# A change to a kernel

A Trainium2 kernel in raw Bass. Each change is traced through the code before it is run; then its result is given, and at the end why.

## The inputs

From the reference program:

~~~python
kernel_name = 'mk_gnn_resnorm_d1_gnn_r8_349c8b'
_drawn_inputs = setup_inputs
def setup_inputs(seed: int=0):
    np.random.seed(seed)
    _w = jnp.asarray
    def _rec_inputs():
        import jax
        import jax.numpy as jnp
        _gk = jax.random.key(seed)
        x = -0.0005121 + 1.001 * jax.random.normal(jax.random.fold_in(_gk, 1), (12500, 32), jnp.float32)
        src = jax.random.randint(jax.random.fold_in(_gk, 2), (200000,), 0, 12500, jnp.int32)
        dst = jax.random.randint(jax.random.fold_in(_gk, 3), (200000,), 0, 12500, jnp.int32)
        _o = jnp.argsort(dst, stable=True)
        src = src[_o]
        dst = dst[_o]
        edge_attr_4 = 0.000398945 + 1.00003 * jax.random.normal(jax.random.fold_in(_gk, 11), (200000, 4), jnp.float32)
        return (x, src, dst, edge_attr_4)
    x, src, dst, edge_attr_4 = _rec_inputs()
    def _L0_gnn_setup():
        import jax, jax.numpy as jnp
        import numpy as np
        N_NODES = 12500
        N_EDGES = 200000
        IN_DIM = 32
        HID = 64
        OUT_DIM = 32
        EDGE_DIM = 4
        key = jax.random.key(seed)
        ks = jax.random.split(key, 12)
        x = jax.random.normal(ks[0], (N_NODES, IN_DIM), dtype=jnp.float32)
        edge_index = jax.random.randint(ks[1], (2, N_EDGES), 0, N_NODES, dtype=jnp.int32)
        edge_attr = jax.random.normal(ks[2], (N_EDGES, EDGE_DIM), dtype=jnp.float32)
        def lin(k, fan_in, fan_out):
            kw, kb = jax.random.split(k)
            bound = 1.0 / np.sqrt(fan_in)
            W = jax.random.uniform(kw, (fan_in, fan_out), minval=-bound, maxval=bound, dtype=jnp.float32)
            b = jax.random.uniform(kb, (fan_out,), minval=-bound, maxval=bound, dtype=jnp.float32)
            return (W, b)
        W1, b1 = lin(ks[3], 2 * IN_DIM, HID)
        W2, b2 = lin(ks[4], HID, 2 * HID)
        W3, b3 = lin(ks[5], 2 * HID, HID)
        W4, b4 = lin(ks[6], HID, OUT_DIM)
        return {'x': x, 'edge_index': edge_index, 'edge_attr': edge_attr, 'W1': W1, 'b1': b1, 'W2': W2, 'b2': b2, 'W3': W3, 'b3': b3, 'W4': W4, 'b4': b4}
    _L0_gnn_all = _L0_gnn_setup()
    _L0_gnn_in = {k: v for k, v in _L0_gnn_all.items() if k in ('W1', 'b1', 'W2', 'b2', 'W3', 'b3', 'W4', 'b4')}
    del _L0_gnn_all
    return {'x': x, 'src': src, 'dst': dst, 'edge_attr_4': edge_attr_4, 'L0_gnn_W1': _L0_gnn_in['W1'], 'L0_gnn_b1': _L0_gnn_in['b1'], 'L0_gnn_W2': _L0_gnn_in['W2'], 'L0_gnn_b2': _L0_gnn_in['b2'], 'L0_gnn_W3': _L0_gnn_in['W3'], 'L0_gnn_b3': _L0_gnn_in['b3'], 'L0_gnn_W4': _L0_gnn_in['W4'], 'L0_gnn_b4': _L0_gnn_in['b4']}
def setup_inputs(seed=0):
    import zlib
    import numpy as np
    out = dict(_drawn_inputs(seed))
    spreads = {}
    factors = {'L0_gnn_W1': 2.815, 'L0_gnn_b1': 8.0, 'L0_gnn_b2': 5.433, 'L0_gnn_b3': 2.688}
    for name, (base, spread) in spreads.items():
        noise = np.random.default_rng([zlib.crc32(name.encode()), seed]).standard_normal(out[name].shape)
        drawn = base * np.exp(spread * noise) if base else spread * noise
        out[name] = jnp.asarray(drawn.astype(out[name].dtype))
    for name, factor in factors.items():
        out[name] = (out[name] * factor).astype(out[name].dtype)
    return out
~~~

## The kernel

This version passes the check below. Parts that the changes do not touch are left out, as marked.

~~~python
import concourse.bass as bass
from concourse import mybir
from contextlib import ExitStack
F32 = mybir.dt.float32
BF16 = mybir.dt.bfloat16
I32 = mybir.dt.int32
ALU = mybir.AluOpType
ACT = mybir.ActivationFunctionType
AX = mybir.AxisListType
N, E = 12500, 200000
D, H1, H2, H3 = 32, 64, 128, 64
O = 32
P = 128
EPS = 1e-5
T = P
J = 4
GE = J * T
G = -(-E // GE)
TILES = G * J
FULL = E // T
HALF = E - FULL * T
BLK = TILES // P
REST = TILES - BLK * P
# ... lines 24 to 36 stand in the diff
    with ctx:
        def sb(name, shape, dt):
# ... lines 39 to 79 stand in the diff
        x_nat = sb("x_nat", [NP, NC * D], F32)
# ... lines 81 to 91 stand in the diff
        h1 = sb("h1", [P, 2, GE], F32)
        h2 = sb("h2", [H2, 2, GE], F32)
        h3 = sb("h3", [P, 2, J, H3 + 1], F32)
        def last(v):
# ... lines 96 to 110 stand in the diff
        p_xc = ps[0:2 * D, 1, :]
        p_h1 = ps[:, 2, :]
        p_h2 = ps[:, 3, :]
# ... lines 114 to 144 stand in the diff
        def rows_of(v):
            return (v[0:BLK * P * T].rearrange("(b p e) -> p b e", p=P, e=T),
                    v[BLK * P * T:FULL * T].rearrange("(p e) -> p e", e=T))
        def end_of_pass(eng, off):
            eng.sem_inc(s_arrive, 1)
            eng.wait_ge(s_open, off + WIN)
        def normalise(pool, n):
# ... lines 152 to 159 stand in the diff
            act.wait_ge(s_var, n + 1)
            nc.scalar.activation(std[:, c0:c0 + w], var[:, c0:c0 + w], ACT.Sqrt, bias=eps[:, 0:1],
                                 scale=1.0 / O).then_inc(s_std, 1)
        def variance(dve, n):
            c0, w = CHUNKS[n]
            dve.wait_ge(s_sq, n + 1)
            nc.vector.tensor_reduce(var[:, c0:c0 + w], zq[:, c0:c0 + w, :], AX.X, ALU.add).then_inc(s_var, 1)
        def inverse(dve, n):
            c0, w = CHUNKS[n]
            dve.wait_ge(s_std, n + 1)
# ... lines 170 to 185 stand in the diff
            sp.dma_start(w1sub[D:2 * D, :], W1[D:2 * D, :]).then_inc(s_w, 16)
            sp.dma_start(w2s[0:H1, :], W2).then_inc(s_w, 16)
# ... lines 188 to 214 stand in the diff
                if not (isinstance(g, int) and g < R):
                    sp.wait_ge(s_px, g - R + 1)
                col = g if isinstance(g, int) else bass.ds(g, 1)
                col = base_i[0:1, g:g + 1] if isinstance(g, int) else base_i[0:1, col]
# ... lines 219 to 225 stand in the diff
                with sp.Fori(1, LOOPS) as i:
                    for u in range(R):
                        load(i * R + u, u)
                for g in range(LOOPS * R, G):
                    load(g, g % R)
                sp.wait_ge(s_acc, G)
                sp.wait_ge(s_arrive, 4)
                for s in per_pass:
                    sp.sem_clear(s)
# ... lines 235 to 307 stand in the diff
                return isinstance(g, int) and g < n
            def relu1(g, v):
                act.wait_ge(s_l1, g + 1)
                if not static_below(g, 2):
                    act.wait_ge(s_l2, g - 1)
                nc.scalar.activation(h1[0:H1, v, :], p_h1[0:H1, :], ACT.Relu, bias=b1s[:, 0:1]).then_inc(s_r1, 1)
            def relu2(g, v):
                act.wait_ge(s_l2, g + 1)
                if not static_below(g, 2):
                    act.wait_ge(s_l3, g - 1)
                nc.scalar.activation(h2[:, v, :], p_h2, ACT.Relu, bias=b2s[:, 0:1]).then_inc(s_r2, 1)
            def relu3(g, v):
                act.wait_ge(s_l3, g + 1)
# ... lines 321 to 324 left out
            def step(s, u, last=False):
                first = isinstance(s, int) and s == 0
                if not first:
                    relu2(s - 1, (u - 1) % 2)
                if not last:
                    relu1(s, u % 2)
                if not first:
                    relu3(s - 1, (u - 1) % 2)
            with act.Fori(0, end, WIN) as off:
# ... lines 334 to 337 left out
                        step(i * R + u, u)
                for s in range(LOOPS * R, G + 1):
                    step(s, s % R, last=s == G)
# ... lines 341 to 347 stand in the diff
            root(act, len(CHUNKS) - 1)
# ... lines 349 to 385 stand in the diff
                for j in range(J):
                    nc.tensor.transpose(p_xc[0:D, j * T:(j + 1) * T], xj[:, u, j, :], ident)
                nc.tensor.matmul(p_xc[D:2 * D, :], xwin[:, u, :], pick[:, v, :], start=True, stop=True).then_inc(s_px, 1)
            def layer1(g, v):
                pe.wait_ge(s_xc, g + 1)
                if not static_below(g, 1):
                    pe.wait_ge(s_r1, g)
                nc.tensor.matmul(p_h1, w1cat[:, :], xcat[:, v, :], start=True, stop=True).then_inc(s_l1, 1)
# ... lines 394 to 398 left out
            def layer3(g, v):
# ... lines 400 to 402 left out
                for j in range(J):
                    part = p_h3[:, j * H3:(j + 1) * H3]
                    nc.tensor.matmul(part, ones3[:, :], b3m[:, :], start=True, stop=False)
                    last = nc.tensor.matmul(part, h2[:, v, j * T:(j + 1) * T], w3s[:, :], start=False, stop=True)
                last.then_inc(s_l3, 1)
            def sum_window(g, v):
                pe.wait_ge(s_r3, g + 1)
                pe.wait_ge(s_oh, g + 1)
                if not static_below(g, 1):
                    pe.wait_ge(s_acc, g)
# ... lines 413 to 422 stand in the diff
                    layer2(s - 1, (u - 1) % 2)
# ... lines 424 to 441 stand in the diff
                    last = nc.tensor.matmul(ps[0:NP, n, c * (O + 1):(c + 1) * (O + 1)],
                                            sums[:, c0 + c:N:NC], w4s[:, :], start=True, stop=True)
                last.then_inc(s_fin, 1)
# ... lines 445 to 490 stand in the diff
            link(nc.vector.tensor_copy(b3p[:, 1, :], b3r[:, 0, :]))
            link(nc.vector.tensor_tensor(b3p[:, 2, :], b3r[:, 0, :], b3p[:, 1, :], ALU.subtract))
            link(nc.vector.tensor_scalar(b3r[:, 0, :], b3p[:, 0, :], cst[0:3, C_MASK:C_MASK + 1], None, ALU.mult))
            link(nc.vector.scalar_tensor_tensor(b3r[:, 1, :], b3p[:, 1, :], cst[0:3, C_MASK + 1:C_MASK + 2], b3r[:, 0, :],
# ... lines 495 to 527 stand in the diff
            def build_pick(g, v):
                dve.wait_ge(s_pd, g + 1)
                if not static_below(g, 2):
                    dve.wait_ge(s_px, g - 1)
                nc.vector.tensor_scalar(pick[:, v, :], p_dst, neg_base[0:K3, at(g)], node_off[0:K3, 0:1], ALU.add,
                                        ALU.is_equal).then_inc(s_pick, 1)
            def copy_x(g, v):
                dve.wait_ge(s_px, g + 1)
                if not static_below(g, 2):
                    dve.wait_ge(s_l1, g - 1)
                nc.vector.tensor_copy(xcat[0:2 * D, v, :], p_xc).then_inc(s_xc, 1)
            def add_sums(g):
                dve.wait_ge(s_agg, g + 1)
# ... lines 541 to 547 stand in the diff
                    dve.wait_ge(s_agg, g - 1)
                nc.vector.tensor_tensor(onehot[:, v, :, :], p_iota.rearrange("p (j w) -> p j w", j=J),
                                        dst_rel[:, at(g), :].rearrange("p a j -> p (a j)").unsqueeze(2)
                                        .to_broadcast([P, J, WIN]), ALU.is_equal).then_inc(s_oh, 1)
            def step(s, u):
# ... lines 553 to 560 stand in the diff
                    build_onehot(s, u % 2)
                if not static or s + 1 < G:
                    build_pick(s + 1, (u + 1) % 2)
            with dve.Fori(0, end, WIN) as off:
# ... lines 565 to 572 left out
                dve.wait_ge(s_acc, G)
                nc.vector.tensor_scalar(base_f[:, :], base_f[:, :], float(WIN), float(N), ALU.add, ALU.min).then_inc(s_acc, 1)
                dve.wait_ge(s_acc, G + 1)
                nc.vector.tensor_copy(base_i[:, :], base_f[:, :]).then_inc(s_acc, 1)
                nc.vector.tensor_scalar(node_off[:, :], node_off[:, :], float(WIN), None, ALU.add).then_inc(s_acc, 1)
# ... lines 578 to 603 stand in the diff
def kernel(**inputs):
    import numpy as _np
# ... lines 606 to 614 left out
    c = _np.zeros((P, C_END), _np.float32)
    c[:, C_ID:C_ID + P] = _np.eye(P)
# ... lines 617 to 624 stand in the diff
    build(nc, *args)
    r = _run(nc, [arrays], core_ids=[0])
    return r.results[0]["out_0"]
~~~

## The check

Each version is built for the chip and then run in the instruction-level simulator with its race detector on. The run must end, and the outputs must be finite and agree with the reference within bounds. A version can fail by a data race, a semaphore race, a deadlock, NaN or inf, wrong values, a read of memory that it has not written, or a refusal by the build. The simulator fills memory that was never written with NaN and refuses most reads of bytes that still belong to an earlier tile. The race detector takes semaphore waits and drains, with what follows from them, as order. Queue order serves between TensorE's matmuls and transposes, except in the row-tile case below; on another engine it does not order a compute instruction's write after an earlier compute instruction's read, whatever the distance. It also counts as data races, when nothing orders them, two engines on one PSUM bank and 32-partition quadrant, reads included; two matmuls from different row tiles of one tiling mode into one bank and quadrant; and two Pool instructions in which different Q7 cores both read or both write the same 16 partitions, the cores being counted from each operand's start partition. A wait on an engine's compute instruction covers its earlier compute instructions. Most reads of SBUF or PSUM bytes last written under another tensor's name are refused, padding included.

## Change 1, to the kernel above

~~~diff
--- before.py
+++ after.py
@@ -24,13 +24,14 @@
 WIN = P // 3
 K3 = 3 * WIN
 NPAD = N + WIN
-R = 4
+R = 6
 LOOPS = (G - R) // R
 NP = 125
 NC = N // NP
 CH = 15
 CHUNKS = [(c, min(CH, NC - c)) for c in range(0, NC, CH)]
-C_ID, C_IOTA, C_PMOD, C_MASK, C_DIG, C_END = 0, P, P + J * WIN, P + J * WIN + 1, P + J * WIN + 4, P + J * WIN + 4 + K3
+XH = 2
+C_ID, C_IOTA, C_PMOD, C_MASK, C_END = 0, P, P + J * WIN, P + J * WIN + 1, P + J * WIN + 4
 def build(nc, x, src, dst, W1, b1, W2, b2, W3, b3, W4, b4, consts, out):
     assert HALF * 2 == T and FULL == TILES - 2 and NP * NC == N
     ctx = ExitStack()
@@ -39,41 +40,40 @@
             return ctx.enter_context(nc.sbuf_tensor(name, shape, dt))
         def sem(name):
             return ctx.enter_context(nc.semaphore(name))
+        assert N < 2 ** 16
         x_parts = nc.dram_tensor("x_parts", (3, NPAD, D), BF16, kind="Internal").ap()
-        dst_digits = nc.dram_tensor("dst_digits", (2, TILES * T), BF16, kind="Internal").ap()
+        dst_parts = nc.dram_tensor("dst_parts", (2, TILES * T), BF16, kind="Internal").ap()
         cst = sb("cst", [P, C_END], F32)
         ident = cst[:, C_ID:C_ID + P]
-        digit_w = sb("digit_w", [2, K3], BF16)
+        ones2 = sb("ones2", [2, K3], BF16)
+        zero = sb("zero", [P, 1], F32)
         ones3 = sb("ones3", [3, P], BF16)
         node_off = sb("node_off", [P, 1], F32)
         w1cat = sb("w1cat", [P, P], F32)
         w1sub = sb("w1sub", [2 * D, H1], F32)
         w2s = sb("w2s", [P, H2], F32)
         w3s = sb("w3s", [H2, H3], F32)
-        w4s = sb("w4s", [H3 + 1, O + 1], F32)
+        w4s = sb("w4s", [P, O + 1], F32)
+        w4mean = sb("w4mean", [H3 + 1, 1], F32)
         b1s = sb("b1s", [H1, 1], F32)
         b2s = sb("b2s", [H2, 1], F32)
         b3s = sb("b3s", [3, H3], F32)
         b3r = sb("b3r", [3, 2, H3], F32)
         b3p = sb("b3p", [3, 3, H3], BF16)
         b3m = sb("b3m", [3, H3], BF16)
-        src_i = sb("src_i", [P, BLK + 1, T], I32)
-        dst_i = sb("dst_i", [P, BLK + 1, T], I32)
+        edge_i = sb("edge_i", [P, 2, BLK + 1, T], I32)
+        src_i, dst_i = edge_i[:, 0, :, :], edge_i[:, 1, :, :]
         edge_f = sb("edge_f", [P, 2, BLK + 1, T], F32)
         src_f, dst_f = edge_f[:, 0, :, :], edge_f[:, 1, :, :]
-        dig_i = sb("dig_i", [P, 2, BLK + 1, T], I32)
-        dig_b = sb("dig_b", [P, 2, BLK + 1, T], BF16)
+        dst_b = sb("dst_b", [P, 2, BLK + 1, T], BF16)
         tile_min = sb("tile_min", [P, BLK + 1], F32)
-        tile_max = sb("tile_max", [P, BLK + 1], F32)
-        diag = sb("diag", [P, 2, BLK + 1, T], F32)
-        diag_min, diag_max = diag[:, 0, :, :], diag[:, 1, :, :]
+        diag = sb("diag", [P, BLK + 1, T], F32)
         ones = sb("ones", [P, P], F32)
         src_t = sb("src_t", [P, TILES], I32)
-        dst_t = sb("dst_t", [P, TILES], F32)
-        dst_rel = dst_t[:, :].rearrange("p (g j) -> p g j", j=J)
+        dst_rel = sb("dst_rel", [P, G, J], F32)
         neg_base = sb("neg_base", [P, G], F32)
-        span = sb("span", [P, G], F32)
-        widest = sb("widest", [P, 1], F32)
+        farthest = sb("farthest", [P, 1], F32)
+        widest = sb("widest", [1, 1], F32)
         passes_end = sb("passes_end", [1, 1], I32)
         base_f = sb("base_f", [1, G], F32)
         base_i = sb("base_i", [1, G], I32)
@@ -81,11 +81,11 @@
         x_res = sb("x_res", [NP, NC * D], F32)
         x_p = sb("x_p", [NP, 3, NC * D], BF16)
         zpad = sb("zpad", [WIN, 3, D], BF16)
-        sums = sb("sums", [H3 + 1, NPAD], F32)
+        sums = sb("sums", [P, NPAD], F32)
         idx = sb("idx", [P, R, J], I32)
         xj = sb("xj", [P, R, J, D], F32)
         xwin = sb("xwin", [K3, R, D], BF16)
-        dig = sb("dig", [2, R, GE], BF16)
+        dstw = sb("dstw", [2, R, GE], BF16)
         pick = sb("pick", [K3, 2, GE], BF16)
         onehot = sb("onehot", [P, 2, J, WIN], F32)
         xcat = sb("xcat", [P, 2, GE], F32)
@@ -96,15 +96,14 @@
             return v[:, 0:NC * O].rearrange("p (c f) -> p c f", f=O)
         cnt = sb("cnt", [NP, NC], F32)
         rcnt = sb("rcnt", [NP, NC], F32)
-        z = last(x_res[:, :])
+        xc = last(x_res[:, :])
         zc = last(edge_f[0:NP, :, :, :].rearrange("p a b e -> p (a b e)"))
-        zq = last(dig_i[0:NP, :, :, :].rearrange("p a b e -> p (a b e)").bitcast(F32))
-        mean = sb("mean", [NP, NC], F32)
+        zq = last(edge_i[0:NP, :, :, :].rearrange("p a b e -> p (a b e)").bitcast(F32))
+        xmean = sb("xmean", [NP, NC], F32)
         var = sb("var", [NP, NC], F32)
         std = sb("std", [NP, NC], F32)
         rstd = sb("rstd", [NP, NC], F32)
         eps = sb("eps", [NP, 1], F32)
-        y = last(diag[0:NP, :, :, :].rearrange("p a b e -> p (a b e)"))
         ps = ctx.enter_context(nc.psum_tensor("ps", [P, 8, 512], F32))
         psf = ps[:, :, :].rearrange("p b n -> p (b n)")
         p_dst = ps[0:K3, 0, :]
@@ -114,31 +113,36 @@
         p_h3 = ps[:, 4, 0:J * H3]
         p_agg = ps[0:H3 + 1, 5, 0:WIN]
         p_iota = ps[:, 6, 0:J * WIN]
-        s_src, s_dst, s_cst = sem("src_in"), sem("dst_in"), sem("cst_in")
+        p_lo, p_hi = psf[:, 0:TILES], psf[:, 2048:2048 + TILES]
+        p_far = ps[0:1, 0, 0:P]
+        s_first, s_src, s_dst, s_cst = sem("first_indices_in"), sem("src_in"), sem("dst_in"), sem("cst_in")
         s_x, s_w = sem("x_in"), sem("weights_in")
         s_srcf, s_dstf = sem("src_as_float"), sem("dst_as_float")
-        s_srcT, s_dstT, s_dstTc, s_idx = sem("src_transposed"), sem("dst_transposed"), sem("dst_columns"), sem("indices")
-        s_diag, s_minb, s_maxb, s_base = sem("diagonals"), sem("tile_min_spread"), sem("tile_max_spread"), sem("bases")
-        s_digi, s_digb, s_digst = sem("digits_int"), sem("digits_bf16"), sem("digits_stored")
-        s_hi, s_mid, s_parts, s_xpst = sem("x_hi"), sem("x_mid"), sem("x_parts_ready"), sem("x_parts_stored")
-        s_res1, s_res2 = sem("x_minus_hi"), sem("x_minus_hi_mid")
-        s_wz = sem("zero_rows_set")
-        s_set, s_w4z = sem("constants_set"), sem("w4_zeroed")
+        s_srcT, s_dstT, s_idx = sem("src_transposed"), sem("dst_transposed"), sem("indices")
+        s_diag, s_minb, s_far, s_farT = sem("diagonals"), sem("minima_spread"), sem("farthest"), sem("farthest_as_row")
+        s_base = sem("bases")
+        s_dhi, s_dlo, s_dst_st = sem("dst_part0"), sem("dst_part1"), sem("dst_parts_stored")
+        s_hi, s_mid, s_lo, s_xst = sem("x_part0"), sem("x_part1"), sem("x_part2"), sem("x_parts_stored")
+        s_res = sem("x_minus_part0")
+        s_ones, s_zero, s_wz, s_set, s_w4z = (sem("ones_set"), sem("zero_set"), sem("zero_rows_set"), sem("pads_set"),
+                                              sem("w4_zeroed"))
+        s_sum0, s_ready = sem("sums_zeroed"), sem("weights_ready")
         s_vc = sem("vector_chain")
-        s_fin, s_rc, s_z, s_zc, s_sq, s_var, s_std, s_rstd, s_y, s_out = (
-            sem("final_product"), sem("z_free"), sem("z_ready"), sem("z_centred"), sem("z_squared"), sem("var_ready"),
-            sem("std_ready"), sem("rstd_ready"), sem("y_ready"), sem("out_stored"))
+        s_fin, s_z, s_sq, s_var, s_std, s_rstd, s_y, s_out = (
+            sem("final_product"), sem("z_ready"), sem("z_squared"), sem("var_ready"), sem("std_ready"),
+            sem("rstd_ready"), sem("y_ready"), sem("out_stored"))
         s_gath = [sem(f"gathered{u}") for u in range(R)]
         s_xwin = [sem(f"window_in{u}") for u in range(R)]
-        s_dig = [sem(f"digits_in{u}") for u in range(R)]
+        s_dwin = [sem(f"dst_row_in{u}") for u in range(R)]
         s_pd, s_px, s_l1, s_l2, s_l3, s_agg = (sem("dst_spread"), sem("x_in_psum"), sem("layer1"), sem("layer2"),
                                                sem("layer3"), sem("window_summed"))
         s_stage = sem("indices_staged")
+        s_stage0 = sem("first_pair_staged")
         s_begun = sem("gathers_begun")
         s_pick, s_oh, s_xc, s_acc = sem("pick_built"), sem("onehot_built"), sem("x_copied"), sem("sums_added")
         s_r1, s_r2, s_r3 = sem("relu1"), sem("relu2"), sem("relu3")
         s_arrive = sem("pass_arrived")
-        per_pass = [*s_gath, *s_xwin, *s_dig, s_pd, s_px, s_l1, s_l2, s_l3, s_agg, s_stage, s_begun, s_pick, s_oh, s_xc, s_acc,
+        per_pass = [*s_gath, *s_xwin, *s_dwin, s_pd, s_px, s_l1, s_l2, s_l3, s_agg, s_stage, s_stage0, s_begun, s_pick, s_oh, s_xc, s_acc,
                     s_r1, s_r2, s_r3, s_arrive]
         s_open = sem("pass_open")
         block = ctx.enter_context(nc.Block())
@@ -152,8 +156,7 @@
             c0, w = CHUNKS[n]
             at = slice(c0, c0 + w)
             pool.wait_ge(s_rstd, n + 1)
-            pool.wait_ge(s_zc, n + 1)
-            nc.gpsimd.tensor_tensor(y[:, at, :], zc[:, at, :], rstd[:, at].unsqueeze(2).to_broadcast([NP, w, O]),
+            nc.gpsimd.tensor_tensor(zc[:, at, :], zc[:, at, :], rstd[:, at].unsqueeze(2).to_broadcast([NP, w, O]),
                                     ALU.mult).then_inc(s_y, 1)
         def root(act, n):
             c0, w = CHUNKS[n]
@@ -170,16 +173,17 @@
             nc.vector.reciprocal(rstd[:, c0:c0 + w], std[:, c0:c0 + w]).then_inc(s_rstd, 1)
         @block.sync
         def _(sp):
-            for v, t, s in ((src, src_i, s_src), (dst, dst_i, s_dst)):
+            def load_edges(v, t, s):
                 full, rest = rows_of(v)
-                half = v[FULL * T:E].rearrange("(a e) -> a e", a=1)
                 sp.dma_start(t[:, 0:BLK, :], full).then_inc(s, 16)
                 sp.dma_start(t[0:REST - 2, BLK, :], rest).then_inc(s, 16)
-                for k in (REST - 2, REST - 1):
-                    for h in (0, HALF):
-                        sp.dma_start(t[k:k + 1, BLK, h:h + HALF], half).then_inc(s, 16)
-                if v is src:
-                    sp.dma_start(cst[:, :], consts).then_inc(s_cst, 16)
+                for h in (0, HALF):
+                    sp.dma_start(t[REST - 2:REST, BLK, h:h + HALF],
+                                 v[FULL * T:E].unsqueeze(0).to_broadcast([2, HALF])).then_inc(s, 16)
+            with nc.allow_non_contiguous_dma("four-byte runs, of two groups only"):
+                sp.dma_start(idx[:, 0:2, :], src[0:2 * GE].rearrange("(g j e) -> e g j", j=J, e=T)).then_inc(s_first, 16)
+            load_edges(dst, dst_i, s_dst)
+            load_edges(src, src_i, s_src)
             sp.wait_ge(s_wz, 1)
             sp.dma_start(w1cat[0:D, 0:H1], W1[D:2 * D, :]).then_inc(s_w, 16)
             sp.dma_start(w1cat[D:2 * D, 0:H1], W1[0:D, :]).then_inc(s_w, 16)
@@ -188,27 +192,25 @@
             sp.dma_start(w3s[:, :], W3).then_inc(s_w, 16)
             sp.dma_start(b1s[:, :], b1.rearrange("(n a) -> n a", a=1)).then_inc(s_w, 16)
             sp.dma_start(b2s[:, :], b2.rearrange("(n a) -> n a", a=1)).then_inc(s_w, 16)
-            for k in range(3):
-                sp.dma_start(b3s[k:k + 1, :], b3.rearrange("(a n) -> a n", a=1)).then_inc(s_w, 16)
+            sp.dma_start(b3s[:, :], b3.unsqueeze(0).to_broadcast([3, H3])).then_inc(s_w, 16)
             sp.wait_ge(s_w4z, 2)
             sp.dma_start(w4s[0:H3, 0:O], W4).then_inc(s_w, 16)
             sp.dma_start(w4s[H3:H3 + 1, 0:O], b4.rearrange("(a n) -> a n", a=1)).then_inc(s_w, 16)
-            sp.wait_ge(s_digb, 4)
-            for d in range(2):
-                row = dst_digits[d, :]
+            sp.wait_ge(s_dhi, 2)
+            sp.wait_ge(s_dlo, 2)
+            for k in range(2):
+                row = dst_parts[k, :]
                 sp.dma_start(row[0:BLK * P * T].rearrange("(b p e) -> p b e", p=P, e=T),
-                             dig_b[:, d, 0:BLK, :]).then_inc(s_digst, 16)
+                             dst_b[:, k, 0:BLK, :]).then_inc(s_dst_st, 16)
                 sp.dma_start(row[BLK * P * T:TILES * T].rearrange("(p e) -> p e", e=T),
-                             dig_b[0:REST, d, BLK, :]).then_inc(s_digst, 16)
-            sp.wait_ge(s_parts, 1)
-            sp.wait_ge(s_mid, 1)
-            sp.wait_ge(s_hi, 1)
+                             dst_b[0:REST, k, BLK, :]).then_inc(s_dst_st, 16)
             sp.wait_ge(s_set, 1)
-            for k in range(3):
-                sp.dma_start(x_parts[k, 0:N, :].rearrange("(p c) f -> p (c f)", p=NP), x_p[:, k, :]).then_inc(s_xpst, 16)
-                sp.dma_start(x_parts[k, N:NPAD, :], zpad[:, k, :]).then_inc(s_xpst, 16)
-            sp.wait_ge(s_digst, 4 * 16)
-            sp.wait_ge(s_xpst, 6 * 16)
+            sp.dma_start(x_parts[:, N:NPAD, :].rearrange("k n f -> n k f"), zpad[:, :, :]).then_inc(s_xst, 16)
+            for k, s in enumerate((s_hi, s_mid, s_lo)):
+                sp.wait_ge(s, XH)
+                sp.dma_start(x_parts[k, 0:N, :].rearrange("(p c) f -> p (c f)", p=NP), x_p[:, k, :]).then_inc(s_xst, 16)
+            sp.wait_ge(s_dst_st, 4 * 16)
+            sp.wait_ge(s_xst, 4 * 16)
             sp.wait_ge(s_base, 1)
             end = sp.value_load(passes_end[0:1, 0:1], min_val=1, max_val=N)
             def load(g, u):
@@ -219,7 +221,7 @@
                 first = sp.value_load(col, min_val=0, max_val=N)
                 sp.dma_start(xwin[:, u, :], x_parts[:, bass.ds(first, WIN), :]).then_inc(s_xwin[u], 16)
                 at = slice(g * GE, (g + 1) * GE) if isinstance(g, int) else bass.ds(g * GE, GE)
-                sp.dma_start(dig[:, u, :], dst_digits[:, at]).then_inc(s_dig[u], 16)
+                sp.dma_start(dstw[:, u, :], dst_parts[:, at]).then_inc(s_dwin[u], 16)
             with sp.Fori(0, end, WIN) as off:
                 for g in range(R):
                     load(g, g)
@@ -235,73 +237,73 @@
                 sp.sem_inc(s_open, WIN)
             for n, (c0, w) in enumerate(CHUNKS):
                 sp.wait_ge(s_y, n + 1)
-                sp.dma_start(out.rearrange("(p c) f -> p c f", p=NP)[:, c0:c0 + w, :], y[:, c0:c0 + w, :]).then_inc(s_out, 16)
+                sp.dma_start(out.rearrange("(p c) f -> p c f", p=NP)[:, c0:c0 + w, :], zc[:, c0:c0 + w, :]).then_inc(s_out, 16)
             sp.wait_ge(s_out, 16 * len(CHUNKS))
         @block.gpsimd
         def _(pool):
             nc.gpsimd.memset(zpad[:, :, :], 0.0).then_inc(s_set, 1)
-            nc.gpsimd.memset(sums[:, :], 0.0).then_inc(s_set, 1)
-            nc.gpsimd.memset(h3[:, :, :, :], 1.0).then_inc(s_set, 1)
             nc.gpsimd.memset(w4s[:, :], 0.0).then_inc(s_w4z, 1)
             pool.wait_ge(s_w4z, 1)
             nc.gpsimd.memset(w4s[H3:H3 + 1, O:O + 1], 1.0).then_inc(s_w4z, 1)
             def gather(g, u):
-                pool.wait_ge(s_stage, g + 1)
-                pool.sem_inc(s_begun, 1)
                 for j in range(J):
                     if isinstance(g, int) and g * J + j == TILES - 1:
                         break
                     pool.indirect_dma_start(out=xj[:, u, j, :], out_offset=None, in_=x,
                                             in_offset=bass.IndirectOffsetOnAxis(ap=idx[:, u, j:j + 1], axis=0))\
                         .then_inc(s_gath[u], 16)
-            for g in range(R):
-                gather(g, g)
+            def gather_turn(i, groups):
+                for u in range(groups):
+                    if u % 2 == 0:
+                        pool.wait_ge(s_stage, i * (R // 2) + u // 2)
+                        if not isinstance(i, int):
+                            pool.sem_inc(s_begun, 1)
+                    gather(i * R + u, u)
+            def gather_first():
+                for g in range(R):
+                    if g and g % 2 == 0:
+                        pool.wait_ge(s_stage, g // 2)
+                    gather(g, g)
+            pool.wait_ge(s_first, 16)
+            gather_first()
             pool.wait_ge(s_base, 1)
             end = pool.value_load(passes_end[0:1, 0:1], min_val=1, max_val=N)
             with pool.Fori(0, end, WIN) as off:
                 with pool.Fori(1, LOOPS) as i:
-                    for u in range(R):
-                        gather(i * R + u, u)
-                for g in range(LOOPS * R, G):
-                    gather(g, g % R)
+                    gather_turn(i, R)
+                for i in range(LOOPS, -(-G // R)):
+                    gather_turn(i, min(R, G - i * R))
                 for u in range(R):
                     pool.wait_ge(s_gath[u], 16 * sum(1 for t in range(TILES - 1) if t // J % R == u))
                 pool.dma_reset(range(s_gath[0].num, s_gath[-1].num + 1))
                 end_of_pass(pool, off)
                 pool.sem_inc(s_begun, 1)
                 with pool.If(off + WIN < end):
-                    for g in range(R):
-                        gather(g, g)
-            for n, (c0, w) in enumerate(CHUNKS):
-                at = slice(c0, c0 + w)
-                pool.wait_ge(s_z, n + 1)
-                nc.gpsimd.tensor_tensor(zc[:, at, :], z[:, at, :],
-                                        mean[:, at].unsqueeze(2).to_broadcast([NP, w, O]),
-                                        ALU.subtract).then_inc(s_zc, 1)
-                if n >= 1:
-                    normalise(pool, n - 1)
-            normalise(pool, len(CHUNKS) - 1)
+                    pool.wait_ge(s_stage0, 1)
+                    gather_first()
+            for n in range(len(CHUNKS)):
+                normalise(pool, n)
         @block.scalar
         def _(act):
+            def piece(h):
+                return slice(h * NC * D // XH, (h + 1) * NC * D // XH)
             act.dma_start(x_nat[:, :], x.rearrange("(p c) f -> p (c f)", p=NP)).then_inc(s_x, 16)
+            act.dma_start(cst[:, :], consts).then_inc(s_cst, 16)
+            act.wait_ge(s_dst, 4 * 16)
+            nc.scalar.activation(dst_b[:, 0, 0:BLK, :], dst_i[:, 0:BLK, :], ACT.Copy).then_inc(s_dhi, 1)
+            nc.scalar.activation(dst_b[0:REST, 0, BLK, :], dst_i[0:REST, BLK, :], ACT.Copy).then_inc(s_dhi, 1)
             act.wait_ge(s_srcT, BLK + 1)
-            for b in range(4):
-                n = min(512, TILES - 512 * b)
-                nc.scalar.activation(src_t[:, 512 * b:512 * b + n], ps[:, b, 0:n], ACT.Copy).then_inc(s_idx, 1)
-            act.wait_ge(s_dstT, BLK + 1)
-            for b in range(4):
-                n = min(512, TILES - 512 * b)
-                nc.scalar.activation(dst_t[:, 512 * b:512 * b + n], ps[:, 4 + b, 0:n], ACT.Copy).then_inc(s_dstTc, 1)
-            act.wait_ge(s_digi, 4)
-            for d in range(2):
-                nc.scalar.activation(dig_b[:, d, 0:BLK, :], dig_i[:, d, 0:BLK, :], ACT.Copy).then_inc(s_digb, 1)
-                nc.scalar.activation(dig_b[0:REST, d, BLK, :], dig_i[0:REST, d, BLK, :], ACT.Copy).then_inc(s_digb, 1)
+            nc.scalar.activation(src_t[:, :], p_lo, ACT.Copy).then_inc(s_idx, 1)
             act.wait_ge(s_x, 16)
-            nc.scalar.activation(x_p[:, 0, :], x_nat[:, :], ACT.Copy).then_inc(s_hi, 1)
-            act.wait_ge(s_res1, 1)
-            nc.scalar.activation(x_p[:, 1, :], x_res[:, :], ACT.Copy).then_inc(s_mid, 1)
-            act.wait_ge(s_w, 12 * 16)
-            act.wait_ge(s_set, 3)
+            for h in range(XH):
+                nc.scalar.activation(x_p[:, 0, piece(h)], x_nat[:, piece(h)], ACT.Copy).then_inc(s_hi, 1)
+            for h in range(XH):
+                act.wait_ge(s_res, h + 1)
+                nc.scalar.activation(x_p[:, 1, piece(h)], x_res[:, piece(h)], ACT.Copy).then_inc(s_mid, 1)
+            act.wait_ge(s_zero, 1)
+            nc.scalar.activation(sums[:, :], zero[:, 0:1].to_broadcast([P, NPAD]), ACT.Copy).then_inc(s_sum0, 1)
+            act.wait_ge(s_w, 10 * 16)
+            act.wait_ge(s_set, 2)
             act.wait_ge(s_base, 1)
             end = act.value_load(passes_end[0:1, 0:1], min_val=1, max_val=N)
             def static_below(g, n):
@@ -341,7 +343,7 @@
                 end_of_pass(act, off)
             for n, (c0, w) in enumerate(CHUNKS):
                 at = slice(c0, c0 + w)
-                act.wait_ge(s_zc, n + 1)
+                act.wait_ge(s_z, n + 1)
                 nc.scalar.activation(zq[:, at, :], zc[:, at, :], ACT.Square).then_inc(s_sq, 1)
                 if n >= 1:
                     root(act, n - 1)
@@ -349,37 +351,34 @@
         @block.tensor
         def _(pe):
             pe.wait_ge(s_cst, 16)
-            pe.wait_ge(s_srcf, 2)
+            for v, bank, ready, done in ((dst_f, 4, s_dstf, s_dstT), (src_f, 0, s_srcf, s_srcT)):
+                pe.wait_ge(ready, 2)
+                for b in range(BLK + 1):
+                    k = P if b < BLK else REST
+                    nc.tensor.transpose(ps[:, bank + b // 4, b % 4 * P:b % 4 * P + k], v[0:k, b, :], ident[0:k, 0:k])\
+                        .then_inc(done, 1)
+            pe.wait_ge(s_ones, 1)
+            pe.wait_ge(s_diag, 2)
+            pe.wait_ge(s_idx, 1)
             for b in range(BLK + 1):
                 k = P if b < BLK else REST
-                nc.tensor.transpose(ps[:, b // 4, b % 4 * P:b % 4 * P + k], src_f[0:k, b, :], ident[0:k, 0:k]).then_inc(s_srcT, 1)
-            pe.wait_ge(s_dstf, 2)
-            for b in range(BLK + 1):
-                k = P if b < BLK else REST
-                nc.tensor.transpose(ps[:, 4 + b // 4, b % 4 * P:b % 4 * P + k], dst_f[0:k, b, :], ident[0:k, 0:k]).then_inc(s_dstT, 1)
-            for n, (diag, bank, free, s) in enumerate(((diag_min, 0, s_idx, s_minb), (diag_max, 4, s_dstTc, s_maxb))):
-                pe.wait_ge(s_diag, 5 if n == 0 else 6)
-                pe.wait_ge(free, 4)
-                for b in range(BLK + 1):
-                    k = P if b < BLK else REST
-                    nc.tensor.matmul(ps[:, bank + b // 4, b % 4 * P:b % 4 * P + k], ones[0:k, :], diag[0:k, b, 0:k],
-                                     start=True, stop=True).then_inc(s, 1)
+                nc.tensor.matmul(ps[:, b // 4, b % 4 * P:b % 4 * P + k], ones[0:k, :], diag[0:k, b, 0:k],
+                                 start=True, stop=True).then_inc(s_minb, 1)
+            pe.wait_ge(s_far, 1)
+            nc.tensor.transpose(p_far, farthest[:, :], ident).then_inc(s_farT, 1)
             pe.wait_ge(s_base, 1)
             end = pe.value_load(passes_end[0:1, 0:1], min_val=1, max_val=N)
-            pe.wait_ge(s_w, 12 * 16)
-            pe.wait_ge(s_wz, 4)
+            pe.wait_ge(s_ready, 1)
             def static_below(g, n):
                 return isinstance(g, int) and g < n
-            def spread_dst(g, u):
-                pe.wait_ge(s_dig[u], turn(g, u, 16))
+            def spread_dst(g, u, i):
+                pe.wait_ge(s_dwin[u], 16 * (i + 1))
                 if not static_below(g, 1):
                     pe.wait_ge(s_pick, g)
-                nc.tensor.matmul(p_dst, digit_w[:, :], dig[:, u, :], start=True, stop=True).then_inc(s_pd, 1)
-            def turn(g, u, n):
-                return (g // R + 1) * n if isinstance(g, int) else (g - u + R) * (n // R)
-            def collect_x(g, u, v):
-                pe.wait_ge(s_gath[u], turn(g, u, 16 * J) - (16 if isinstance(g, int) and g == G - 1 else 0))
-                pe.wait_ge(s_xwin[u], turn(g, u, 16))
+                nc.tensor.matmul(p_dst, ones2[:, :], dstw[:, u, :], start=True, stop=True).then_inc(s_pd, 1)
+            def collect_x(g, u, i, v):
+                pe.wait_ge(s_gath[u], 16 * J * (i + 1) - (16 if isinstance(g, int) and g == G - 1 else 0))
+                pe.wait_ge(s_xwin[u], 16 * (i + 1))
                 pe.wait_ge(s_pick, g + 1)
                 if not static_below(g, 1):
                     pe.wait_ge(s_xc, g)
@@ -413,10 +412,10 @@
                 for j in range(J):
                     last = nc.tensor.matmul(p_agg, h3[:, v, j, :], onehot[:, v, j, :], start=j == 0, stop=j == J - 1)
                 last.then_inc(s_agg, 1)
-            def step(s, u):
+            def step(s, i, u):
                 static = isinstance(s, int)
                 if not static or s < G:
-                    collect_x(s, u, u % 2)
+                    collect_x(s, u, i, u % 2)
                 if not static or s >= 2:
                     sum_window(s - 2, u % 2)
                 if not static or 1 <= s <= G:
@@ -424,18 +423,18 @@
                 if not static or s < G:
                     layer1(s, u % 2)
                 if not static or s + 1 < G:
-                    spread_dst(s + 1, (u + 1) % R)
+                    spread_dst(s + 1, (u + 1) % R, i + (u + 1) // R)
                 if not static or 1 <= s <= G:
                     layer3(s - 1, (u - 1) % 2)
             with pe.Fori(0, end, WIN) as off:
-                spread_dst(0, 0)
+                spread_dst(0, 0, 0)
                 for s in range(R):
-                    step(s, s)
+                    step(s, 0, s)
                 with pe.Fori(1, LOOPS) as i:
                     for u in range(R):
-                        step(i * R + u, u)
+                        step(i * R + u, i, u)
                 for s in range(LOOPS * R, G + 2):
-                    step(s, s % R)
+                    step(s, s // R, s % R)
                 end_of_pass(pe, off)
             for n, (c0, w) in enumerate(CHUNKS):
                 for c in range(w):
@@ -445,46 +444,77 @@
         @block.vector
         def _(dve):
             chain = [0]
+            def piece(h):
+                return slice(h * NC * D // XH, (h + 1) * NC * D // XH)
             def at(g):
                 return slice(g, g + 1) if isinstance(g, int) else bass.ds(g, 1)
-            def stage_indices(g, u):
-                nc.vector.tensor_copy(idx[:, u, :], src_t[:, :].rearrange("p (g j) -> p g j", j=J)[:, at(g), :]
-                                      .rearrange("p a j -> p (a j)")).then_inc(s_stage, 1)
+            def stage_pair(g, u, s):
+                w = min(2 * J, TILES - g * J) if isinstance(g, int) else 2 * J
+                nc.vector.tensor_copy(idx[:, :, :].rearrange("p a j -> p (a j)")[:, u * J:u * J + w],
+                                      src_t[:, bass.ds(g * J, w)]).then_inc(s, 1)
             def link(ins):
                 chain[0] += 1
                 ins.then_inc(s_vc, 1)
                 dve.wait_ge(s_vc, chain[0])
             nc.vector.memset(w1cat[:, :], 0.0).then_inc(s_wz, 1)
-            nc.vector.memset(w2s[H1:P, :], 0.0).then_inc(s_wz, 1)
-            nc.vector.memset(xcat[2 * D:P, :, :], 0.0).then_inc(s_wz, 1)
-            nc.vector.memset(h1[H1:P, :, :], 0.0).then_inc(s_wz, 1)
-            dve.wait_ge(s_src, 6 * 16)
+            nc.vector.memset(zero[:, :], 0.0).then_inc(s_zero, 1)
+            nc.vector.memset(ones[:, :], 1.0).then_inc(s_ones, 1)
+            nc.vector.memset(h3[:, :, :, :], 1.0).then_inc(s_set, 1)
+            nc.vector.memset(w2s[H1:P, :], 0.0)
+            nc.vector.memset(ones2[:, :], 1.0)
+            nc.vector.memset(ones3[:, :], 1.0)
+            nc.vector.memset(eps[:, :], EPS)
+            dve.wait_ge(s_dst, 4 * 16)
+            nc.vector.tensor_copy(dst_f[:, 0:BLK, :], dst_i[:, 0:BLK, :]).then_inc(s_dstf, 1)
+            nc.vector.tensor_copy(dst_f[0:REST, BLK, :], dst_i[0:REST, BLK, :]).then_inc(s_dstf, 1)
+            dve.wait_ge(s_dstf, 2)
+            nc.vector.tensor_reduce(tile_min[:, 0:BLK], dst_f[:, 0:BLK, :], AX.X, ALU.min)
+            link(nc.vector.tensor_reduce(tile_min[0:REST, BLK:BLK + 1], dst_f[0:REST, BLK, :], AX.X, ALU.min))
+            dve.wait_ge(s_cst, 16)
+            nc.vector.tensor_tensor(diag[:, 0:BLK, :], ident.unsqueeze(1).to_broadcast([P, BLK, P]),
+                                    tile_min[:, 0:BLK].unsqueeze(2).to_broadcast([P, BLK, P]), ALU.mult).then_inc(s_diag, 1)
+            nc.vector.tensor_scalar(diag[0:REST, BLK, :], ident[0:REST, :], tile_min[0:REST, BLK:BLK + 1], None,
+                                    ALU.mult).then_inc(s_diag, 1)
+            dve.wait_ge(s_src, 4 * 16)
             nc.vector.tensor_copy(src_f[:, 0:BLK, :], src_i[:, 0:BLK, :]).then_inc(s_srcf, 1)
             nc.vector.tensor_copy(src_f[0:REST, BLK, :], src_i[0:REST, BLK, :]).then_inc(s_srcf, 1)
-            dve.wait_ge(s_dst, 6 * 16)
-            nc.vector.tensor_copy(dst_f[:, 0:BLK, :], dst_i[:, 0:BLK, :]).then_inc(s_dstf, 1)
-            nc.vector.tensor_copy(dst_f[0:REST, BLK, :], dst_i[0:REST, BLK, :]).then_inc(s_dstf, 1)
-            for d, (op, k) in enumerate(((ALU.arith_shift_right, 7), (ALU.bitwise_and, P - 1))):
-                nc.vector.tensor_scalar(dig_i[:, d, 0:BLK, :], dst_i[:, 0:BLK, :], k, None, op).then_inc(s_digi, 1)
-                nc.vector.tensor_scalar(dig_i[0:REST, d, BLK, :], dst_i[0:REST, BLK, :], k, None, op).then_inc(s_digi, 1)
-            dve.wait_ge(s_dstf, 2)
-            for t, op in ((tile_min, ALU.min), (tile_max, ALU.max)):
-                nc.vector.tensor_reduce(t[:, 0:BLK], dst_f[:, 0:BLK, :], AX.X, op)
-                link(nc.vector.tensor_reduce(t[0:REST, BLK:BLK + 1], dst_f[0:REST, BLK, :], AX.X, op))
-            nc.vector.memset(ones[:, :], 1.0).then_inc(s_diag, 1)
-            dve.wait_ge(s_cst, 16)
-            for diag, t in ((diag_min, tile_min), (diag_max, tile_max)):
-                nc.vector.tensor_tensor(diag[:, 0:BLK, :], ident.unsqueeze(1).to_broadcast([P, BLK, P]),
-                                        t[:, 0:BLK].unsqueeze(2).to_broadcast([P, BLK, P]), ALU.mult).then_inc(s_diag, 1)
-                nc.vector.tensor_scalar(diag[0:REST, BLK, :], ident[0:REST, :], t[0:REST, BLK:BLK + 1], None,
-                                        ALU.mult).then_inc(s_diag, 1)
-            nc.vector.memset(ones3[:, :], 1.0).then_inc(s_diag, 1)
-            dve.wait_ge(s_hi, 1)
-            nc.vector.tensor_tensor(x_res[:, :], x_nat[:, :], x_p[:, 0, :], ALU.subtract).then_inc(s_res1, 1)
-            nc.vector.tensor_copy(digit_w[:, :], cst[0:2, C_DIG:C_DIG + K3])
+            dve.wait_ge(s_dhi, 2)
+            nc.vector.tensor_tensor(dst_b[:, 1, 0:BLK, :], dst_f[:, 0:BLK, :], dst_b[:, 0, 0:BLK, :],
+                                    ALU.subtract).then_inc(s_dlo, 1)
+            nc.vector.tensor_tensor(dst_b[0:REST, 1, BLK, :], dst_f[0:REST, BLK, :], dst_b[0:REST, 0, BLK, :],
+                                    ALU.subtract).then_inc(s_dlo, 1)
+            dve.wait_ge(s_idx, 1)
+            for g in range(2, R, 2):
+                stage_pair(g, g, s_stage)
+            for h in range(XH):
+                dve.wait_ge(s_hi, h + 1)
+                nc.vector.tensor_tensor(x_res[:, piece(h)], x_nat[:, piece(h)], x_p[:, 0, piece(h)],
+                                        ALU.subtract).then_inc(s_res, 1)
+            dve.wait_ge(s_minb, BLK + 1)
+            link(nc.vector.tensor_reduce(neg_base[:, :], p_lo.rearrange("p (g j) -> p g j", j=J), AX.X,
+                                         ALU.min, negate=True))
+            link(nc.vector.tensor_scalar(base_f[:, :], neg_base[0:1, :], -1.0, None, ALU.mult))
+            nc.vector.tensor_copy(base_i[:, :], base_f[:, :])
+            dve.wait_ge(s_dstT, BLK + 1)
+            link(nc.vector.tensor_tensor(dst_rel[:, :, :], p_hi.rearrange("p (g j) -> p g j", j=J),
+                                         neg_base[:, :].unsqueeze(2).to_broadcast([P, G, J]), ALU.add))
+            nc.vector.tensor_reduce(farthest[:, :], dst_rel[:, :, :].rearrange("p g j -> p (g j)"), AX.X,
+                                    ALU.max).then_inc(s_far, 1)
+            for h in range(XH):
+                dve.wait_ge(s_mid, h + 1)
+                nc.vector.tensor_tensor(x_p[:, 2, piece(h)], x_res[:, piece(h)], x_p[:, 1, piece(h)],
+                                        ALU.subtract).then_inc(s_lo, 1)
+            dve.wait_ge(s_farT, 1)
+            link(nc.vector.tensor_reduce(widest[:, :], p_far, AX.X, ALU.max))
+            link(nc.vector.tensor_scalar(passes_end[:, :], widest[:, :], 1.0, None, ALU.add))
+            nc.vector.memset(dst_rel[HALF:P, G - 1, J - 2:J - 1], -1.0)
+            nc.vector.memset(dst_rel[:, G - 1, J - 1:J], -1.0)
             nc.vector.tensor_copy(node_off[:, :], cst[:, C_PMOD:C_PMOD + 1])
-            nc.vector.memset(eps[:, :], EPS)
-            dve.wait_ge(s_w, 12 * 16)
+            link(nc.vector.tensor_copy(p_iota, cst[:, C_IOTA:C_IOTA + J * WIN]))
+            nc.vector.memset(zero[:, :], 0.0).then_inc(s_base, 1)
+            nc.vector.memset(xcat[2 * D:P, :, :], 0.0)
+            nc.vector.memset(h1[H1:P, :, :], 0.0)
+            dve.wait_ge(s_w, 10 * 16)
             nc.vector.tensor_tensor(w1cat[D:2 * D, 0:H1], w1cat[D:2 * D, 0:H1], w1sub[D:2 * D, :], ALU.subtract)
             link(nc.vector.tensor_copy(b3p[:, 0, :], b3s[:, :]))
             link(nc.vector.tensor_tensor(b3r[:, 0, :], b3s[:, :], b3p[:, 0, :], ALU.subtract))
@@ -495,33 +525,16 @@
                                                 ALU.mult, ALU.add))
             link(nc.vector.scalar_tensor_tensor(b3r[:, 0, :], b3p[:, 2, :], cst[0:3, C_MASK + 2:C_MASK + 3], b3r[:, 1, :],
                                                 ALU.mult, ALU.add))
-            link(nc.vector.tensor_copy(b3m[:, :], b3r[:, 0, :]))
-            dve.wait_ge(s_idx, 4)
-            for g in range(R):
-                stage_indices(g, g)
-            dve.wait_ge(s_minb, BLK + 1)
-            link(nc.vector.tensor_reduce(neg_base[:, :], psf[:, 0:TILES].rearrange("p (g j) -> p g j", j=J), AX.X,
-                                         ALU.min, negate=True))
-            link(nc.vector.tensor_scalar(base_f[:, :], neg_base[0:1, :], -1.0, None, ALU.mult))
-            nc.vector.tensor_copy(base_i[:, :], base_f[:, :])
-            dve.wait_ge(s_dstTc, 4)
-            link(nc.vector.tensor_tensor(dst_rel[:, :, :], dst_t[:, :].rearrange("p (g j) -> p g j", j=J),
-                                         neg_base[:, :].unsqueeze(2).to_broadcast([P, G, J]), ALU.add))
-            nc.vector.memset(dst_rel[HALF:P, G - 1, J - 2:J - 1], -1.0)
-            nc.vector.memset(dst_rel[:, G - 1, J - 1:J], -1.0)
-            dve.wait_ge(s_maxb, BLK + 1)
-            link(nc.vector.tensor_reduce(span[:, :], psf[:, 2048:2048 + TILES].rearrange("p (g j) -> p g j", j=J), AX.X,
-                                         ALU.max))
-            link(nc.vector.tensor_tensor(span[:, :], span[:, :], neg_base[:, :], ALU.add))
-            link(nc.vector.tensor_reduce(widest[:, :], span[:, :], AX.X, ALU.max))
-            link(nc.vector.tensor_scalar(passes_end[:, :], widest[0:1, :], 1.0, None, ALU.add))
-            link(nc.vector.tensor_copy(p_iota, cst[:, C_IOTA:C_IOTA + J * WIN]))
-            dve.wait_ge(s_mid, 1)
-            dve.wait_ge(s_res1, 1)
-            nc.vector.tensor_tensor(x_p[:, 2, :], x_res[:, :], x_p[:, 1, :], ALU.subtract).then_inc(s_parts, 1)
-            dve.wait_ge(s_parts, 1)
-            dve.wait_ge(s_set, 3)
-            nc.vector.memset(widest[:, :], 0.0).then_inc(s_base, 1)
+            link(nc.vector.tensor_reduce(w4mean[:, :], w4s[0:H3 + 1, 0:O], AX.X, ALU.add))
+            link(nc.vector.tensor_scalar(w4mean[:, :], w4mean[:, :], -1.0 / O, None, ALU.mult))
+            nc.vector.tensor_scalar(w4s[0:H3 + 1, 0:O], w4s[0:H3 + 1, 0:O], w4mean[:, 0:1], None, ALU.add)
+            nc.vector.tensor_copy(b3m[:, :], b3r[:, 0, :]).then_inc(s_ready, 1)
+            xv = x_nat[:, :].rearrange("p (c f) -> p c f", f=D)
+            link(nc.vector.tensor_reduce(xmean[:, :], xv, AX.X, ALU.add))
+            link(nc.vector.tensor_scalar(xmean[:, :], xmean[:, :], 1.0 / D, None, ALU.mult))
+            dve.wait_ge(s_lo, XH)
+            nc.vector.tensor_tensor(xc, xv, xmean[:, :].unsqueeze(2).to_broadcast([NP, NC, D]), ALU.subtract)
+            dve.wait_ge(s_sum0, 1)
             end = dve.value_load(passes_end[0:1, 0:1], min_val=1, max_val=N)
             def static_below(g, n):
                 return isinstance(g, int) and g < n
@@ -541,7 +554,7 @@
                 if not static_below(g, 1):
                     dve.wait_ge(s_acc, g)
                 first = dve.value_load(base_i[0:1, at(g)], min_val=0, max_val=N)
-                win = sums[:, bass.ds(first, WIN)]
+                win = sums[0:H3 + 1, bass.ds(first, WIN)]
                 nc.vector.tensor_tensor(win, win, p_agg, ALU.add).then_inc(s_acc, 1)
             def build_onehot(g, v):
                 if not static_below(g, 2):
@@ -553,8 +566,8 @@
                 static = isinstance(s, int)
                 if not static or s < G:
                     copy_x(s, u % 2)
-                if not static or s + R < G:
-                    stage_indices(s + R, u)
+                if u % 2 and (not static or s + R - 1 < G):
+                    stage_pair(s + R - 1, u - 1, s_stage)
                 if not static or s >= 2:
                     add_sums(s - 2)
                 if not static or s < G:
@@ -578,26 +591,23 @@
                 nc.vector.tensor_scalar(p_iota, p_iota, float(WIN), None, ALU.add).then_inc(s_acc, 1)
                 dve.wait_ge(s_acc, G + 4)
                 end_of_pass(dve, off)
-                for g in range(R):
-                    stage_indices(g, g)
-            xv = x_nat[:, :].rearrange("p (c f) -> p c f", f=D)
+                stage_pair(0, 0, s_stage0)
+                for g in range(2, R, 2):
+                    stage_pair(g, g, s_stage)
             for n, (c0, w) in enumerate(CHUNKS):
                 cs = slice(c0, c0 + w)
                 prod = ps[0:NP, n, 0:w * (O + 1)].rearrange("p (c f) -> p c f", f=O + 1)
                 dve.wait_ge(s_fin, n + 1)
                 link(nc.vector.tensor_scalar(cnt[:, cs], prod[:, :, O], 1.0, None, ALU.max))
                 link(nc.vector.reciprocal(rcnt[:, cs], cnt[:, cs]))
-                link(nc.vector.tensor_tensor(z[:, cs, :], prod[:, :, 0:O], rcnt[:, cs].unsqueeze(2).to_broadcast([NP, w, O]),
-                                             ALU.mult))
-                link(nc.vector.tensor_tensor(z[:, cs, :], z[:, cs, :], xv[:, cs, :], ALU.add))
-                link(nc.vector.tensor_reduce(mean[:, cs], z[:, cs, :], AX.X, ALU.add))
-                nc.vector.tensor_scalar(mean[:, cs], mean[:, cs], 1.0 / O, None, ALU.mult).then_inc(s_z, 1)
                 if n >= 1:
                     variance(dve, n - 1)
-                if n >= 2:
-                    inverse(dve, n - 2)
+                link(nc.vector.tensor_tensor(zc[:, cs, :], prod[:, :, 0:O],
+                                             rcnt[:, cs].unsqueeze(2).to_broadcast([NP, w, O]), ALU.mult))
+                nc.vector.tensor_tensor(zc[:, cs, :], zc[:, cs, :], xc[:, cs, :], ALU.add).then_inc(s_z, 1)
+                if n >= 1:
+                    inverse(dve, n - 1)
             variance(dve, len(CHUNKS) - 1)
-            inverse(dve, len(CHUNKS) - 2)
             inverse(dve, len(CHUNKS) - 1)
 _INS = ['x', 'src', 'dst', 'L0_gnn_W1', 'L0_gnn_b1', 'L0_gnn_W2', 'L0_gnn_b2', 'L0_gnn_W3', 'L0_gnn_b3', 'L0_gnn_W4',
         'L0_gnn_b4']
@@ -617,8 +627,6 @@
     c[:, C_IOTA:C_IOTA + J * WIN] = _np.tile(_np.arange(WIN), J)
     c[:, C_PMOD] = _np.arange(P) % WIN
     c[0:3, C_MASK:C_MASK + 3] = _np.eye(3)
-    c[0, C_DIG:C_DIG + K3] = P
-    c[1, C_DIG:C_DIG + K3] = 1
     arrays["in_consts"] = c
     args.append(nc.dram_tensor("in_consts", c.shape, _mybir.dt.from_np(c.dtype), kind="ExternalInput").ap())
     args.append(nc.dram_tensor("out_0", (N, O), F32, kind="ExternalOutput").ap())
~~~

### Trace

1. Hunks in the diff's order.
- Constants: R becomes 6, XH=2 is new, C_DIG goes.
- Tensors: `dst_parts`, `ones2`, `zero`, `w4mean`, `edge_i`, `dst_b`, `dst_rel`, `farthest` are new. `w4s` and `sums` grow to 128 rows, and `diag` halves.
- Aliases: `xc` lies on x_res, `zc` on edge_f, `zq` on edge_i. `p_lo` is banks 0-3, `p_hi` banks 4-7, `p_far` bank 0.
- Semaphores: s_first, s_far, s_farT, s_dhi, s_dlo, s_stage0, s_zero, s_sum0, s_ready and others are new.
- SP: first indices by DMA, broadcast loads, three merged b3 loads, waits per x part.
- Pool: gathers in pairs, `sums` and `h3` memsets removed, tail normalises in place.
- ACT: `dst_b` part 0, one wide `src_t` copy, x in two pieces, `sums` zeroed from `zero`.
- PE: dst transposed first, one minima pass, a `farthest` transpose, turns counted by i.
- DVE: setup reordered, pairs staged, `w4s` centred, `xc` prepared, s_base carried by a memset of `zero`, tail shortened.

2. Group counts. G=391, TILES=1564, BLK=12, REST=28, HALF=64, WIN=42, K3=126. With R=6, LOOPS=385//6=64, so Fori covers groups 6 to 383 and 384 to 390 are static. Pool runs `range(64, 66)`: turn 64 has 6 groups, turn 65 has 1. All 391 are covered.

3. Do the paired stagings match the waits? Pair g should bring s_stage to g/2. The setup stages g=2 and 4 (values 1, 2). Step 1 stages g=6 in slots 0 and 1 (value 3), and Pool at i=1, u=0 waits for 1*3+0=3. Step 383 stages g=388 (194), which turn 64 at u=4 awaits as 192+2=194. Step 385 stages g=390 with w=min(8, 4)=4 (195), and turn 65 awaits 195. The counts agree.

4. Can staging overwrite indices still in use? At s=1 slots 0 and 1 are rewritten after `copy_x(1)` has waited `s_px` >= 2. PE raised that after `s_gath[0]` and `s_gath[1]` reached 64, so both gathers are over. Group 390 expects 16*4*66-16 on slot 0, and Pool leaves out exactly tile 1563.

5. DMA counts. `load_edges` issues two plus two DMAs, matching `4 * 16`. Weights: two w1cat, w1sub, w2s, w3s, b1s, b2s, b3s, two w4s make 10, matching `10 * 16`. x parts: one pad plus three make 4. dst parts: two rows times two make 4. None is short.

6. Is `sp.wait_ge(s_set, 1)` ambiguous, since Pool's zpad memset and DVE's h3 memset both increment it? SP has already waited `s_w4z` 2, which covers Pool's earlier zpad memset, and `s_dlo` 2, which covers DVE's earlier h3 memset. Both increments precede the wait, so zpad is safe and the wait has one outcome.

7. Values of dst. dst is below 12500; rounding to bf16 leaves an integer of magnitude at most 32, exact in bf16. `ones2` times the two parts returns dst exactly. The span of 512 sorted edges averages 32 nodes, and `farthest` takes the maximum over all columns, then `p_far` over partitions. The duplicated half tiles add no new node. passes_end is correct.

8. PSUM in the setup. PE writes banks 4-7 from dst, then 0-3 from src. ACT reads `p_lo` after `s_srcT` 13, and PE overwrites it after `s_idx` 1. DVE reads it after `s_minb` 13. `p_far` goes into bank 0 only after `s_far`, later than the linked read of `p_lo`. `p_iota` in bank 6 is written by the engine that read `p_hi`, after links. No two engines meet in a bank here.

9. DVE hazards without links. The -1.0 memsets of `dst_rel` follow the `farthest` reduce, which reads it; `dve.wait_ge(s_farT, 1)` passes through PE's `s_far` wait and closes that. `xc` overwrites x_res after `dve.wait_ge(s_lo, XH)`, and ACT's reads of x_res are covered by `s_mid`.

10. Setup memsets read by PE: `w2s[H1:P]`, `ones2`, `ones3`, `xcat[2*D:P]` and `h1[H1:P]` all stand before the `b3m` copy that raises `s_ready`, which PE awaits. That closes them all.

11. `sums`. ACT writes it with `nc.scalar.activation(sums[:, :], zero[:, 0:1].to_broadcast([P, NPAD]), ACT.Copy).then_inc(s_sum0, 1)`, 12542 elements per partition, and DVE waits `s_sum0` before the loop. Rows 65 to 127 are zero, as are those rows of `w4s`, so the final product is sound.

12. What of the operand `zero`? Its first writer is `nc.vector.memset(zero[:, :], 0.0).then_inc(s_zero, 1)`, and ACT waits for it. There is a second writer, though: `nc.vector.memset(zero[:, :], 0.0).then_inc(s_base, 1)`. Is it ordered after ACT's read? DVE's last waits on ACT before it are `s_mid` 1 and 2. On ACT's queue the sums activation comes after both `s_mid` activations, so those waits do not cover it. The `s_farT` wait leads to PE, which had waited on ACT only through `s_idx`, earlier still. `link` waits concern DVE alone.

13. The other direction: is the second memset ordered before ACT's read? ACT waits `s_base` only after issuing the sums activation, and `s_zero` is raised by the first memset. DVE's `dve.wait_ge(s_sum0, 1)` stands well below the memset. Neither direction has an edge.

14. Can they coincide? By the Trainium skill's page "ScalarE: Activation LUTs", an activation takes about 0.833 ns per element, so this read of `zero` lasts some 10 µs. It starts as the second `s_mid` piece ends, while DVE has a 1600-element subtract, two tiny reduces, small memsets and a copy before the memset. Both put 0.0 there, so the data come out right, but a write beside a read of the same 4 bytes per partition is unordered all the same.

15. Remaining places. In the tail, `s_z` rises once per chunk, ACT squares `zc`, and Pool multiplies `zc` in place only after `s_rstd`, which follows `s_var` and `s_sq`; stores follow `s_y`. Turn counts on PE: s=5 spreads group 6 with i=1, slot 0, wait 32, right. SBUF shrinks in dst_i, dig_i and diag by more than the extra slots add.

16. Weighing. Counts, values, PSUM and tail close. The open one is DVE's second memset of `zero` against ACT's broadcast read of it while zeroing `sums`, unordered on every schedule. A data race is forecast; the equal value written is the only thing that could hide it.

Verdict before the run: it fails with a data race (chance of passing: 8 in 100).

### Result

The version failed with a data race.

~~~text
RaceCondition: Single-core race (core 0)
WRITE(zero) without proper synchronization with prior op READ(zero) which is Activation instruction #10, but this WRITE is only synchronized with Activation instructions through #9.
Prior Instruction I-930 : ACT Activation wait:S[zero_set]>=1 out=[dt.float32@sums_set:[[12542, 128], [1, 12542]]] in=[dt.float32@zero_set:[[1, 128], [0, 12542]], 0, 1, 0] func=ActivationFunctionType.Copy  update:S[sums_zeroed]++1
Current Instruction I-2094 : DVE Memset wait:S[vector_chain]>=7 out=[dt.float32@zero_set:[[1, 128], [1, 1]]] mode=Const constant=0  update:S[bases]++1
~~~

## Trying a fix

Step 12 found this fault. The READ is ACT's `sums` activation, I-930, Activation #10; the WRITE is DVE's second `zero` memset, I-2094, covered only through #9. `s_base` needs a carrier without an early reader: the small `eps` memset, whose first reader is ACT's tail.

~~~diff
--- before.py
+++ after.py
@@ -464,5 +464,4 @@
             nc.vector.memset(ones2[:, :], 1.0)
             nc.vector.memset(ones3[:, :], 1.0)
-            nc.vector.memset(eps[:, :], EPS)
             dve.wait_ge(s_dst, 4 * 16)
             nc.vector.tensor_copy(dst_f[:, 0:BLK, :], dst_i[:, 0:BLK, :]).then_inc(s_dstf, 1)
@@ -512,5 +511,5 @@
             nc.vector.tensor_copy(node_off[:, :], cst[:, C_PMOD:C_PMOD + 1])
             link(nc.vector.tensor_copy(p_iota, cst[:, C_IOTA:C_IOTA + J * WIN]))
-            nc.vector.memset(zero[:, :], 0.0).then_inc(s_base, 1)
+            nc.vector.memset(eps[:, :], EPS).then_inc(s_base, 1)
             nc.vector.memset(xcat[2 * D:P, :, :], 0.0)
             nc.vector.memset(h1[H1:P, :, :], 0.0)
~~~

`zero` keeps one write, before `s_zero`, so ACT's read has no rival. The moved `eps` memset still raises `s_base` once, after the linked `p_iota` copy, and covers the same earlier writes; ACT reads `eps` only after `s_var`. No count or space total changes. The remaining risk is a second fault in the main loop or the tail, which the stopped run never reached; recounted waits there look closed. Chance of passing: 83 in 100.

The patched version passed the check.

The run confirms the repair in the simulator; the patched version was not run on a chip. It cures the race: `zero` keeps a single write, and `s_base` still rises after the same setup writes. Apart from dropping the second memset of `zero`, only the place of the `eps` memset moves, from early in the setup, so nothing else of the change is given up. The `xcat[2 * D:P]` memset just below could carry the increment as well.

## Why change 1 failed

Between engines the check's race detector takes only waits, drains and what follows from them as order, so a write on one engine after another engine's read needs an edge even where the value is unchanged.

The starting kernel had the same kind of carrier, `nc.vector.memset(widest[:, :], 0.0)`, but there `widest` was used by VectorE alone.

By the code the removed write stored 0.0 over 0.0, so a chip would read zero either way.

The trace in hindsight. The forecast was right. Steps 12 and 13 decided it: they follow the waits between the second memset of `zero` and the broadcast read, in both directions, and the message confirms the missing edge.

Some side remarks are false. Step 14 counts "two tiny reduces" after the last `s_mid` wait; the code has one reduce, into `widest`, and a `tensor_scalar` into `passes_end`. It also counts "a copy" before the memset, where the code has two, into `node_off` and `p_iota`. Step 15 says "SBUF shrinks in dst_i"; that buffer moved at full size into `edge_i`, and of the three buffers named there the savings are `dig_i`, 13312 bytes per partition, and half of `diag`, 6656.

The patched version leaves the turn counts, DMA totals and tail as they were, so its pass settles those doubts for the simulator.

To carry over. A dummy write that carries a semaphore increment is a write like any other: list every other read and write of its target, and find what orders each of them before it or after it, such as a wait or a drain, even if the value written is unchanged.
